# A change to a kernel

A Trainium2 kernel in raw Bass. Each change is traced through the code before it is run; then its result is given, and at the end why.

## The inputs

The reference program's inputs, by name, type and shape:

~~~text
x: float32 [32, 100, 256]
ctx_1024: float32 [32, 361, 256]
mask_1x1xSxS2_ff0: float32 [1, 1, 100, 361]
mask_1xSxS2_bk1: bool [1, 100, 361]
mask_Bx1xSxS2_ff0: float32 [32, 1, 100, 361]
L0_xattn_position_encoding: float32 [1, 1024, 256]
L0_xattn_content_bias: float32 [16, 64]
L0_xattn_position_bias: float32 [16, 64]
L0_xattn_segment_encoding: float32 [2, 16, 64]
L0_xattn_segment_bias: float32 [16, 64]
L0_xattn_Wq: float32 [256, 16, 64]
L0_xattn_Wk: float32 [256, 16, 64]
L0_xattn_Wv: float32 [256, 16, 64]
L0_xattn_Wr: float32 [256, 16, 64]
L0_xattn_Wo: float32 [256, 16, 64]
L0_xattn_ln1_gamma: float32 [256]
L0_xattn_ln1_beta: float32 [256]
L0_xattn_W1: float32 [256, 1024]
L0_xattn_b1: float32 [1024]
L0_xattn_W2: float32 [1024, 256]
L0_xattn_b2: float32 [256]
L0_xattn_ln2_gamma: float32 [256]
L0_xattn_ln2_beta: float32 [256]
L1_xattn_attn_norm_w: float32 [256]
L1_xattn_to_qkv_w: float32 [256, 3072]
L1_xattn_to_out_w: float32 [1024, 256]
L1_xattn_persist_mem: float32 [16, 16, 64]
L1_xattn_mem_pool_norm_w: float32 [256]
L1_xattn_to_mem_tokens_w: float32 [256, 256]
L1_xattn_ff_norm_w: float32 [256]
L1_xattn_ff_w1: float32 [256, 1364]
L1_xattn_ff_b1: float32 [1364]
L1_xattn_ff_w2: float32 [682, 256]
L1_xattn_ff_b2: float32 [256]
L2_xattn_ln1_w: float32 [256]
L2_xattn_ln2_w: float32 [256]
L2_xattn_Wq: float32 [256, 1024]
L2_xattn_Wk: float32 [256, 256]
L2_xattn_Wv: float32 [256, 256]
L2_xattn_Wo: float32 [1024, 256]
L2_xattn_Wgate: float32 [256, 1024]
L2_xattn_Wup: float32 [256, 1024]
L2_xattn_Wdown: float32 [1024, 256]
L3_xattn_wq: float32 [256, 256]
L3_xattn_wk: float32 [256, 256]
L3_xattn_wv: float32 [256, 256]
L3_xattn_wo: float32 [256, 256]
L3_xattn_bo: float32 [256]
L3_xattn_gq: float32 [256]
L3_xattn_gkv: float32 [256]
~~~

## The kernel

This version passes the check below. Parts that the changes do not touch are left out, as marked.

~~~python
from contextlib import ExitStack
import numpy as np
import concourse.bass as bass
from concourse import mybir
F32 = mybir.dt.float32
F32R = mybir.dt.float32r
U8 = mybir.dt.uint8
ALU = mybir.AluOpType
ACT = mybir.ActivationFunctionType
AX = mybir.AxisListType
B, T, C, H = 32, 100, 361, 256
P = 128
KT = H // P
CT = 121
# ... lines 15 to 18 left out
UH = 8
UNITS = 2 * B
NEG = -1e30
class Signal:
    def __init__(self, nc, name, window, per, full, by=1):
        self.sem = nc.alloc_semaphore(name)
        self.window, self.per, self.full, self.by = window, per, full, by
    def at(self, u, i=None):
        i = self.per - 1 if i is None else i
        first, last = self.window
        if isinstance(u, int):
            before = self.per * max(0, min(u - 1, last) - first + 1)
            return self.by * (before + (i + 1 if first <= u <= last else 0))
        before = self.per * (self.full - first)
        return u * (self.per * self.by) + self.by * (before - self.full * self.per + i + 1)
def runs(window, u):
    return not isinstance(u, int) or window[0] <= u <= window[1]
def starts(u):
    return isinstance(u, int) and u == -1
def row(ap, i):
    if isinstance(i, int):
        return ap[i]
    names = " ".join(f"d{k}" for k in range(1, len(ap.shape)))
    rest = tuple(slice(None) for _ in ap.shape[1:])
# ... lines 43 to 47 left out
    def __init__(self, n, d, keys, key_tiles, aux, banks, at=None):
        self.n, self.d = n, d
        self.keys = keys
        self.key_tiles = key_tiles
        self.sw = key_tiles[-1][0] + key_tiles[-1][1]
        self.ncols = keys + keys % 2
        self.aux = aux
        self.banks = banks
        self.at = at or {}
        self.ot = UH * d // P
WIDE = [(0, CT), (CT, CT), (2 * CT, CT)]
LAYERS = [
    Layer(0, 64, C, WIDE,
          {(0, 0): "Q", (0, 1): "V", (1, 0): "T", (1, 1): "V", (2, 0): "W", (2, 1): "V", (3, 0): "G", (3, 1): "G", (4, 0): "GK",
           (4, 1): "G", (5, 0): "GK", (5, 1): "G", (6, 0): "K", (6, 1): "G", (7, 0): "K", (7, 1): "G"},
          {"K": [0, 2], "V": [0, 2], "Q": [1], "T": [1], "W": [1], "G": [1]}, {"Q_own": 0, "Q_position": 1, "Q_content": 5}),
    Layer(1, 64, T + 32, [(0, T), (T, 32)],
          {(0, 0): "Q", (1, 0): "K", (2, 1): "V", (3, 1): "T", (5, 0): "W"},
          {"Q": [0], "V": [2], "W": [1], "K": [1], "T": [0]}, {"Q_sum": 3, "K_sum": 4}),
    Layer(2, 64, C, WIDE,
          {(0, 0): "Q", (1, 0): "K", (2, 1): "V", (3, 1): "T", (5, 0): "W"},
          {"Q": [0], "V": [2], "W": [1], "K": [1], "T": [0]},
          {"Q_sum": 3, "K_sum": 4, "Q_hi": 4, "K_hi": 5, "Q_lo": 5, "K_lo": 6}),
    Layer(3, 16, C, WIDE,
          {(0, 0): "Q", (1, 0): "K", (2, 0): "K", (3, 0): "V", (4, 0): "T", (5, 1): "W"},
          {"Q": [0], "K": [1, 2], "V": [0], "T": [1], "W": [2]}),
]
AUX_WINDOW = {"Q": W_N, "K": W_N, "G": W_N, "V": W_A, "T": W_O, "W": W_O}
def attention(nc, ctx, L, W, io):
    n = L.n
    def sb(name, shape, dt=F32):
        return ctx.enter_context(nc.sbuf_tensor(f"a{n}_{name}", shape, dt))
    def sig(name, window, per, by=1):
        return Signal(nc, f"a{n}_{name}", window, per, A_FULL, by)
    S = [sb(f"scores{p}", [T, UH, L.sw]) for p in range(2)]
    V = [sb(f"values{p}", [CT, len(L.key_tiles), UH, L.d]) for p in range(2)]
    PT = [sb(f"probsT{p}", [P, len(L.key_tiles) * T]) for p in range(2)]
# ... lines 85 to 90 left out
    xres = sb("residual", [T, H])
    Yacc, Yout = sb("yacc", [T, H]), sb("yout", [T, H])
# ... lines 93 to 129 left out
    setup = nc.alloc_semaphore(f"a{n}_setup")
    extras = nc.alloc_semaphore(f"a{n}_extras")
    sp_gate = nc.alloc_semaphore(f"a{n}_sp_gate")
    gate = nc.alloc_semaphore(f"a{n}_gate")
# ... lines 134 to 147 left out
    batch_sem = {k: nc.alloc_semaphore(f"a{n}_{k}") for k in ("xT_in", "res_in", "y_out", "ctxK_in", "ctxV_in")}
    if n == 0:
# ... lines 150 to 155 left out
        split_hi = nc.alloc_semaphore("a0_split_hi")
        split_lo = nc.alloc_semaphore("a0_split_lo")
# ... lines 158 to 165 left out
    if n == 1:
        vx_in = [nc.alloc_semaphore(f"a1_vx{p}") for p in range(2)]
        kx_done = sig("kx_done", W_N, 1)
    if n == 2:
        m_in = [nc.alloc_semaphore(f"a2_mask{p}") for p in range(2)]
# ... lines 171 to 179 left out
    for m, (_, k) in enumerate(flat):
# ... lines 181 to 210 left out
    def _(pe):
# ... lines 212 to 285 left out
                pe.wait_ge(done["T"].sem, done["T"].at(u))
# ... lines 287 to 290 left out
        def scores(u, par, i):
# ... lines 292 to 296 left out
            if n == 0:
# ... lines 298 to 300 left out
                if i % 2 == 0:
                    pe.wait_ge(done["K"].sem, done["K"].at(u - 1, i // 2))
# ... lines 303 to 306 left out
                    pe.wait_ge(roped["Q"].sem, roped["Q"].at(u - 1))
                    pe.wait_ge(roped["K"].sem, roped["K"].at(u - 1))
# ... lines 309 to 314 left out
                    pe.wait_ge(done["K"].sem, done["K"].at(u - 1))
# ... lines 316 to 320 left out
                    pe.wait_ge(done["Q"].sem, done["Q"].at(u - 1))
                if i % 4 == 0:
                    pe.wait_ge(done["K"].sem, done["K"].at(u - 1, i // 4))
# ... lines 324 to 340 left out
        def weigh(u, j, par, i):
# ... lines 342 to 344 left out
                pe.wait_ge(done["V"].sem, done["V"].at(u - 1))
# ... lines 346 to 349 left out
            last = len(L.key_tiles) - 1
# ... lines 351 to 358 left out
        def step(u, j, par):
            if starts(u):
                pe.wait_ge(setup, 1)
                if n == 1:
                    pe.wait_ge(extras, 32)
            for i in range(UH):
                if runs(W_A, u):
                    scores(u, par, i)
                products(u, j, par, i, 0)
                if runs(W_W, u):
                    transposes(u, par, i)
                    if i > 0:
                        weigh(u, j, par, i - 1)
                products(u, j, par, i, 1)
            if runs(W_W, u):
                weigh(u, j, par, UH - 1)
        loop(pe, step)
    @block.vector
    def _(dve):
        def rope(u, par, k, m):
            _, _, bank = order[m]
            npar = 1 - par
            tile, swapped, cosb = (qf, qsw, qcos) if k == "Q" else ((Kn if n == 1 else kf), ksw, kcos)
            wide = n == 1 or k == "Q"
# ... lines 383 to 406 left out
                dve.wait_ge(done["K"].sem, done["K"].at(u - 1))
# ... lines 408 to 415 left out
            dve.wait_ge(roped["Q"].sem, roped["Q"].at(u))
# ... lines 417 to 426 left out
            dve.wait_ge(roped["K"].sem, roped["K"].at(u))
# ... lines 428 to 430 left out
                              ALU.subtract).then_inc(done["K"].sem, 1)
# ... lines 432 to 436 left out
                dve.wait_ge(aux_mm["Q"].sem, aux_mm["Q"].at(u))
# ... lines 438 to 446 left out
                   .then_inc(done["Q"].sem, 1)
# ... lines 448 to 452 left out
                    dve.wait_ge(done["Q"].sem, done["Q"].at(u))
# ... lines 454 to 459 left out
                                  Kst[npar][64:128, 2 * i + 1, :].bitcast(F32), ALU.subtract).then_inc(done["K"].sem, 1)
# ... lines 461 to 463 left out
                                         ALU.mult, ALU.add).then_inc(done["K"].sem, 1)
# ... lines 465 to 467 left out
                                         Qh[npar][:, :, :].bitcast(F32), ALU.mult, ALU.subtract).then_inc(done["Q"].sem, 1)
# ... lines 469 to 472 left out
                dve.wait_ge(aux_mm["W"].sem, aux_mm["W"].at(u))
                if par == 0:
                    dve.wait_ge(batch_sem["res_in"], 16 * (j - 1) + 16)
                    dve.tensor_tensor(Yacc[:, :], src[0:T, 0:H], xres[:, :], ALU.add).then_inc(done["W"].sem, 1)
                else:
                    dve.wait_ge(done["W"].sem, done["W"].at(u - 1))
                    dve.wait_ge(batch_sem["y_out"], 16 * (j - 1))
                    dve.tensor_tensor(Yout[:, :], src[0:T, 0:H], Yacc[:, :], ALU.add).then_inc(done["W"].sem, 1)
        def score(u, j, par, i):
# ... lines 482 to 495 left out
            add = {0: dst, 1: W["mask"][:, :] if n == 1 else None, 2: mask[par][:, :] if n == 2 else None}[n]
# ... lines 497 to 521 left out
                dve.wait_ge(aux_mm["T"].sem, aux_mm["T"].at(u))
# ... lines 523 to 549 left out
        def step(u, j, par):
            for i in range(UH):
                if runs(W_A, u):
                    score(u, j, par, i)
                evacuate_part(u, j, par, i, 0)
                if runs(W_W, u):
                    if i % 2 == 0:
                        move_even(u, i)
                evacuate_part(u, j, par, i, 1)
                if n in (1, 2) and runs(W_N, u):
                    for k in "QK":
                        if L.at[f"{k}_sum"] == i:
                            rope_sum(u, j, par, k)
                    if L.at.get("Q_lo") == i:
                        queries_low(u, par)
                    if L.at.get("K_lo") == i:
                        keys_low(u, par)
            if runs(W_A, u):
                exp_bias(u, par)
            if runs(W_W, u):
                normalise(u, par)
        loop(dve, step)
    @block.scalar
    def _(act):
# ... lines 574 to 586 left out
                act.wait_ge(aux_mm["K"].sem, aux_mm["K"].at(u, i))
# ... lines 588 to 592 left out
                act.wait_ge(aux_mm["K"].sem, aux_mm["K"].at(u, i))
                act.wait_ge(done["K"].sem, done["K"].at(u - 1, i))
# ... lines 595 to 598 left out
                act.wait_ge(aux_mm["Q"].sem, aux_mm["Q"].at(u))
# ... lines 600 to 615 left out
                act.wait_ge(aux_mm["V"].sem, aux_mm["V"].at(u, i))
# ... lines 617 to 625 left out
                    act.copy(dst, sv).then_inc(done["V"].sem, 1)
# ... lines 627 to 630 left out
                    ins.then_inc(done["V"].sem, 1)
# ... lines 632 to 635 left out
                    ins.then_inc(done["V"].sem, 1)
            if k == "T":
                act.wait_ge(aux_mm["T"].sem, aux_mm["T"].at(u))
                act.wait_ge(aux_mm["W"].sem, aux_mm["W"].at(u - 1))
                act.copy(OTs[:, :], src[:, 0:L.ot * T]).then_inc(done["T"].sem, 1)
# ... lines 641 to 657 left out
            act.wait_ge(roped["Q"].sem, roped["Q"].at(u))
# ... lines 659 to 664 left out
            act.wait_ge(roped["K"].sem, roped["K"].at(u))
# ... lines 666 to 681 left out
        def step(u, j, par):
            if starts(u):
                act.wait_ge(setup, 1)
                if n == 0:
                    split(-1)
            if runs(W_W, u):
                softmax(u, par, 0)
            for i in range(UH):
                if runs(W_W, u) and i + 1 < UH:
                    softmax(u, par, i + 1)
                if n == 0 and i == 3 and par == 1 and runs((0, UNITS - 3), u):
                    act.wait_ge(aux_mm["V"].sem, aux_mm["V"].at(u))
                    split(j)
                evacuate_part(u, j, par, i, 0)
                if runs(W_W, u) and i % 2 == 1:
                    move_odd(u, i)
                evacuate_part(u, j, par, i, 1)
                if runs(W_N, u):
                    if L.at.get("Q_own") == i:
                        queries_own(u)
                    for s, stage in enumerate(("Q_position", "Q_content")):
                        if L.at.get(stage) == i:
                            queries_twice(u, par, s)
                    if L.at.get("Q_hi") == i:
                        queries_high(u, par)
                    if L.at.get("K_hi") == i:
                        keys_high(u, par)
        loop(act, step)
    @block.gpsimd
    def _(pool):
        def add_mask(u, par, g):
            pool.wait_ge(b_in[g].sem, b_in[g].at(u))
            s = S[1 - par][:, 4 * g:4 * g + 4, 0:C]
            pool.tensor_tensor(s, s, W["cmask"][:, None, :].to_broadcast([T, 4, C]), ALU.add).then_inc(b_add[g].sem, 1)
        def step(u, j, par):
            if n == 0:
                if starts(u):
                    pool.wait_ge(setup, 1)
                if runs(W_N, u):
                    for s, (full, own, lo) in enumerate(((qpf, qpo, Lp), (qcf, qco, Lc[1 - par]))):
# ... lines 722 to 726 left out
                        pool.tensor_tensor(lo[:, :, :], full[:, :, :], own[:, :, :].bitcast(F32), ALU.subtract).then_inc(qlo.sem, 1)
# ... lines 728 to 735 left out
            if n in (1, 2) and runs(W_N, u):
                if starts(u):
                    pool.wait_ge(setup, 1)
                for k in "QK":
# ... lines 740 to 746 left out
                    pool.tensor_tensor(t, t, sv, ALU.mult).then_inc(sind[k].sem, 1)
# ... lines 748 to 750 left out
    def _(sp):
# ... lines 752 to 755 left out
        def step(u, j, par):
# ... lines 757 to 779 left out
                sp.wait_ge(done["W"].sem, done["W"].at(u - 1))
                sp.dma_start(xres[:, :], src).then_inc(batch_sem["res_in"], 16)
            if par == 0 and runs((0, UNITS - 4), u):
                ctx_next, xT_next = ctx_src(j + 1) if n != 1 else None, xT_src(j + 1)
                last = aux_mm["K"] if n == 1 else aux_mm["Q"]
                sp.wait_ge(last.sem, last.at(u))
# ... lines 786 to 789 left out
                if n >= 2:
                    sp.wait_ge(aux_mm["K"].sem, aux_mm["K"].at(u))
                    load_ctx(cK, ctx_next, batch_sem["ctxK_in"])
            if par == 1 and n >= 1 and runs((0, UNITS - 3), u):
                src = xT_src(j + 1) if n == 1 else ctx_src(j + 1)
                sp.wait_ge(aux_mm["V"].sem, aux_mm["V"].at(u))
# ... lines 796 to 801 left out
                sp.wait_ge(done["W"].sem, done["W"].at(u))
                sp.dma_start(dst, Yout[:, :]).then_inc(batch_sem["y_out"], 16)
            if n == 0 and runs(W_N, u):
                for g in range(2):
                    sp.wait_ge(b_in[g].sem, b_in[g].at(u - 1))
                    sp.sem_inc(sp_gate, 1)
# ... lines 808 to 810 left out
                    if runs(W_W, u):
                        sp.sem_inc(sp_gate, 1)
# ... lines 813 to 818 left out
def context_pass(nc, ctx, ident, io):
    def sb(name, shape, dt=F32):
        return ctx.enter_context(nc.sbuf_tensor(f"c_{name}", shape, dt))
    EVERY = (0, B - 1)
    FULL = 2
    def sig(name, per, by=1):
        return Signal(nc, f"c_{name}", EVERY, per, FULL, by)
# ... lines 826 to 833 left out
    setup = nc.alloc_semaphore("c_setup")
    loaded = [nc.alloc_semaphore(f"c_in{p}") for p in range(2)]
    stored = [nc.alloc_semaphore(f"c_out{p}") for p in range(2)]
    gate = nc.alloc_semaphore("c_gate")
    m_out = nc.alloc_semaphore("c_means_out")
# ... lines 839 to 849 left out
    def _(sp):
# ... lines 851 to 867 left out
    def _(dve):
# ... lines 869 to 873 left out
        def step(b, j, p):
            dve.wait_ge(loaded[p], 32 * j + 32)
            for t in range(NCT):
                ins = dve.bn_stats(bn[:, t, :], X[p][:, t, :])
            ins.then_inc(stats.sem, 1)
            dve.wait_ge(stats.sem, stats.at(b))
            dve.sem_inc(gate, 1)
            for t in range(NCT):
                ins = dve.bn_aggr(mv[:, t, :], bn[:, t, :])
            ins.then_inc(aggr.sem, 1)
            dve.wait_ge(aggr.sem, aggr.at(b))
            dve.tensor_tensor(ms2[:, :], mv[:, :, 0], mv[:, :, 0], ALU.mult).then_inc(mean2.sem, 1)
            dve.wait_ge(mean2.sem, mean2.at(b))
            dve.wait_ge(rooted.sem, rooted.at(b - 1))
            dve.tensor_tensor(ms[:, :], ms2[:, :], mv[:, :, 1], ALU.add).then_inc(meansq.sem, 1)
            dve.wait_ge(rooted.sem, rooted.at(b))
            dve.reciprocal(rs[:, :], sd[:, :]).then_inc(inv.sem, 1)
            dve.wait_ge(inv.sem, inv.at(b))
            dve.wait_ge(summed.sem, summed.at(b))
            for t in range(NCT):
                ins = dve.tensor_scalar(X[p][:, t, :], X[p][:, t, :], rs[:, t:t + 1], None, ALU.mult)
            ins.then_inc(scaled.sem, 1)
            dve.wait_ge(turned.sem, turned.at(b, 0))
            if not isinstance(b, int) or b >= 2:
                dve.wait_ge(stored[p], 16 * j)
            dve.tensor_copy(XT[p][:, 0, :], ps[2 * p][:, 0:CP]).then_inc(moved.sem, 1)
            at = slice(b, b + 1) if isinstance(b, int) else bass.ds(b, 1)
            dve.tensor_copy(means[:, :, at].rearrange("p k a -> p (k a)"), ps[4][:, 0:2 * KT:2]).then_inc(mcopied.sem, 1)
        loop(dve, step)
    @block.scalar
    def _(act):
        act.wait_ge(setup, 1)
        def step(b, j, p):
            dst = row(io["ctxnT"], b).rearrange("(k p) c -> p k c", k=KT)
            act.wait_ge(meansq.sem, meansq.at(b))
            act.wait_ge(inv.sem, inv.at(b - 1))
            act.activation(sd[:, :], ms[:, :], ACT.Sqrt, bias=eps[0:CT, 0:1]).then_inc(rooted.sem, 1)
            act.wait_ge(moved.sem, moved.at(b, 0))
            act.wait_ge(turned.sem, turned.at(b, 1))
            if not isinstance(b, int) or b >= 2:
                act.wait_ge(stored[p], 16 * j)
            act.copy(XT[p][:, 1, :], ps[2 * p + 1][:, 0:CP]).then_inc(moved.sem, 1)
            act.wait_ge(moved.sem, moved.at(b))
            act.dma_start(dst, XT[p][:, :, :]).then_inc(stored[p], 16)
        loop(act, step)
    @block.tensor
    def _(pe):
        pe.wait_ge(setup, 1)
        def step(b, j, p):
            pe.wait_ge(loaded[p], 32 * j + 32)
            pe.wait_ge(mcopied.sem, mcopied.at(b - 1))
            for k in range(KT):
                for t in range(NCT):
                    mm = pe.matmul(ps[4][:, 2 * k:2 * k + 2], X[p][:, t, k * P:(k + 1) * P], ones[:, :], start=(t == 0), stop=(t == NCT - 1))
            mm.then_inc(summed.sem, 1)
            pe.wait_ge(scaled.sem, scaled.at(b))
            pe.wait_ge(moved.sem, moved.at(b - 2))
            for k in range(KT):
                for t in range(NCT):
                    mm = pe.transpose(ps[2 * p + k][:, t * CT:(t + 1) * CT], X[p][:, t, k * P:(k + 1) * P], ident[0:CT, 0:CT])
                mm.then_inc(turned.sem, 1)
        loop(pe, step)
GB = 4
NG = B // GB
# ... lines 938 to 943 stand in the diff
    def sb(name, shape, dt=F32):
# ... lines 945 to 956 stand in the diff
    ZT = sb("zT", [P, KT, GT])
    hf = [sb(f"hidden{p}", [P, GT]) for p in range(2)]
    sg = [sb(f"silu{p}", [P, GT]) for p in range(2)]
    Hh, Hl = sb("h_hi", [P, NF, GT], F32R), sb("h_lo", [P, NF, GT], F32R)
    st = {k: {"bn": sb(f"{k}_bn", [T, GB, 6]), "mv": sb(f"{k}_mv", [T, GB, 2]), "m2": sb(f"{k}_m2", [T, GB]),
              "v": sb(f"{k}_v", [T, GB]), "sd": sb(f"{k}_sd", [T, GB]), "rs": sb(f"{k}_rs", [T, GB])} for k in ("pre", "post", "next")}
# ... lines 963 to 972 stand in the diff
        norms["post"] = F_POST
    N = {k: {s: sig(f"{k}_{s}", w, 1) for s in ("bn", "mv", "m2", "v", "sd", "rs", "out", "g", "b")} for k, w in norms.items()}
    p_mm, p_hi, p_lo = sig("p_mm", F_PRE, KT), sig("p_hi", F_PRE, KT), sig("p_lo", F_PRE, KT)
    q_mm, q_done = sig("q_mm", F_POST, KT), sig("q_done", F_POST, KT)
    h_mm, h_act, h_val = sig("h_mm", F_MID, NF), sig("h_act", F_MID, NF), sig("h_val", F_MID, NF)
    h_hi, h_lo = sig("h_hi", F_MID, NF), sig("h_lo", F_MID, NF)
    o_mm, o_done = sig("o_mm", F_MID, GB), sig("o_done", F_MID, GB)
    resid, base, gbase = sig("resid", F_PRE, 1), sig("base", F_PRE, 1), sig("zg", F_POST, 1)
    zg2 = sig("zg2", F_POST, 1)
# ... lines 982 to 1003 stand in the diff
                    for g, bank in enumerate(banks):
                        c0 = g * W["f"] + f0
                        for k in range(KT):
                            for a, (wi, xi) in enumerate(((0, 0), (0, 1), (1, 0))):
# ... lines 1008 to 1038 stand in the diff
        for c, e in enumerate((eps_pre, eps_post, eps_next)):
            dve.memset(epst[:, c:c + 1], e)
        dve.drain().then_inc(setup, 1)
        def norm(s, k, src, dst, centred):
            a, g = st[k], N[k]
            for t in range(GB):
                ins = dve.bn_stats(a["bn"][:, t, :], src[:, t, :])
            ins.then_inc(g["bn"].sem, 1)
            dve.wait_ge(g["bn"].sem, g["bn"].at(s))
            dve.sem_inc(gate, 1)
            for t in range(GB):
                ins = dve.bn_aggr(a["mv"][:, t, :], a["bn"][:, t, :])
            ins.then_inc(g["mv"].sem, 1)
            dve.wait_ge(g["mv"].sem, g["mv"].at(s))
            dve.tensor_tensor(a["m2"][:, :], a["mv"][:, :, 0], a["mv"][:, :, 0], ALU.mult).then_inc(g["m2"].sem, 1)
            dve.wait_ge(g["m2"].sem, g["m2"].at(s))
            if centred:
                dve.tensor_copy(a["v"][:, :], a["mv"][:, :, 1]).then_inc(g["v"].sem, 1)
            else:
                dve.tensor_tensor(a["v"][:, :], a["m2"][:, :], a["mv"][:, :, 1], ALU.add).then_inc(g["v"].sem, 1)
            dve.wait_ge(g["sd"].sem, g["sd"].at(s))
            dve.reciprocal(a["rs"][:, :], a["sd"][:, :]).then_inc(g["rs"].sem, 1)
            dve.wait_ge(g["rs"].sem, g["rs"].at(s))
            for t in range(GB):
                if centred:
                    ins = dve.tensor_scalar(dst[:, t, :], src[:, t, :], a["mv"][:, t, 0:1], a["rs"][:, t:t + 1], ALU.subtract, ALU.mult)
# ... lines 1065 to 1119 stand in the diff
        act.wait_ge(setup, 1)
        def root(s, k):
            c = ("pre", "post", "next").index(k)
# ... lines 1123 to 1229 stand in the diff
    loaded = nc.alloc_semaphore(f"{name}_loaded")
    scaled = nc.alloc_semaphore(f"{name}_scaled")
    high = nc.alloc_semaphore(f"{name}_high")
    with nc.Block() as block:
        @block.sync
        def _(sp):
            for dst, src in loads:
                sp.dma_start(dst, src).then_inc(loaded, 16)
            sp.wait_ge(loaded, 16 * len(loads))
        @block.vector
        def _(dve):
            dve.wait_ge(loaded, 16 * len(loads))
            for src, dst, gain in scales:
                for k in range(src.shape[1]):
                    ins = dve.tensor_scalar(dst[:, k, :], src[:, k, :], gain[:, k:k + 1], None, ALU.mult)
# ... lines 1245 to 1247 left out
            for q, (full, hi, lo) in enumerate(splits):
                dve.wait_ge(high, q + 1)
                dve.tensor_tensor(lo, full, hi.bitcast(F32), ALU.subtract)
        @block.scalar
        def _(act):
# ... lines 1253 to 1255 left out
            for full, hi, lo in splits:
                act.copy(hi, full).then_inc(high, 1)
# ... lines 1258 to 1269 left out
def setup_layer0(nc, ctx, io):
    W = tiles(nc, ctx, "w0", {
        "wq": (P, KT, 1024), "wk": ("pair", P, KT, 1024), "wv": ("pair", P, KT, 1024), "wo": (P, 8, H),
        "we": (P, KT, 2, 2 * UH), "ce": (1, 2, 2 * UH), "ones": (1, P), "pb": (P, 8), "cb": (P, 8),
        "segm": (T, NR), "cmask": (T, C), "ident": (P, P)})
# ... lines 1275 to 1281 left out
    with ExitStack() as tmp:
# ... lines 1283 to 1286 left out
        loaded, zeroed, sflt = (nc.alloc_semaphore(f"t0_{k}") for k in ("loaded", "zeroed", "seg_float"))
        dz, dsk, dld = (nc.alloc_semaphore(f"t0_{k}") for k in ("seg_cleared", "seg_skewed", "seg_back"))
        r_mm, r_hi, r_lo = (nc.alloc_semaphore(f"t0_{k}") for k in ("r_mm", "r_hi", "r_lo"))
        e_mm = nc.alloc_semaphore("t0_e_mm")
# ... lines 1291 to 1294 left out
        with nc.Block() as block:
            @block.sync
            def _(sp):
# ... lines 1298 to 1309 left out
            def _(dve):
# ... lines 1311 to 1317 left out
                for q in range(8):
# ... lines 1319 to 1321 left out
                    dve.tensor_tensor(W["rst"][0:64, odd, :], src[64:128, 0:NR], W["rst"][64:128, odd, :].bitcast(F32),
                                      ALU.subtract).then_inc(r_lo, 1)
            @block.scalar
            def _(act):
                for q in range(8):
                    act.wait_ge(r_mm, q + 1)
                    act.copy(W["rst"][0:64, 2 * q, :], ps[q % 2][0:64, 0:NR])
                    act.copy(W["rst"][64:128, 2 * q + 1, :], ps[q % 2][64:128, 0:NR]).then_inc(r_hi, 1)
# ... lines 1330 to 1339 left out
            def _(pe):
# ... lines 1341 to 1354 left out
def setup_layer1(nc, ctx, io):
    W = tiles(nc, ctx, "w1", {
        "wq": (P, KT, 1024), "wk": (P, KT, 1024), "wv": (P, KT, 1024), "wo": (P, 8, H), "ident": (P, P), "gain": (P, KT),
        "cosq": (P, T), "sinq": (P, T), "cosk": (P, T), "sink": (P, T), "mask": (T, T + 32),
        "memk": (P, B, 8), "perk": (P, 8, 16)})
    with ExitStack() as tmp:
# ... lines 1361 to 1365 left out
        s = {k: nc.alloc_semaphore(f"t1_{k}") for k in names}
# ... lines 1367 to 1372 left out
        with nc.Block() as block:
            @block.sync
            def _(sp):
# ... lines 1376 to 1381 left out
            def _(dve):
                dve.memset(t["avg"][:, :], 1.0 / H)
                dve.memset(t["eps"][:, :], 1.1920929e-07)
                dve.drain().then_inc(s["ready"], 1)
                dve.wait_ge(s["loaded"], 16 * len(loads))
                dve.tensor_tensor(t["sq"][:, :, :], t["means"][:, :, :], t["means"][:, :, :], ALU.mult).then_inc(s["squared"], 1)
# ... lines 1388 to 1400 left out
            def _(act):
                act.wait_ge(s["ready"], 1)
                act.wait_ge(s["ms_mm"], 1)
                act.activation(t["sd"][:, :], ps[0][:, 0:B], ACT.Sqrt, bias=t["eps"][:, 0:1]).then_inc(s["rooted"], 1)
                act.wait_ge(s["tok_mm"], KT)
                for k in range(KT):
                    act.copy(t["tok"][:, k, :], ps[1][:, k * B:(k + 1) * B]).then_inc(s["tok_sb"], 1)
                act.wait_ge(s["kv_mm"], 1)
                act.copy(W["memk"][:, :, :].rearrange("p b t -> p t b"), ps[2][:, 0:8 * B].rearrange("p (t b) -> p t b", t=8))
                for g in range(2):
                    act.wait_ge(s["kv_mm"], 2 + g)
                    act.copy(t["memv"][:, g * 512:(g + 1) * 512], ps[3 + g][0:B, :]).then_inc(s["v_sb"], 1)
            @block.tensor
            def _(pe):
                pe.wait_ge(s["ready"], 1)
# ... lines 1416 to 1438 left out
    W = tiles(nc, ctx, "w2", {
        "wq": (P, KT, 1024), "wk": (P, KT, H), "wv": (P, KT, H), "wo": (P, 8, H), "ident": (P, P), "gain": (P, KT),
        "cosq": (P, T), "sinq": (P, T), "cosk": (P, C), "sink": (P, C)})
# ... lines 1442 to 1449 left out
    W = tiles(nc, ctx, "w3", {
        "wq": (P, KT, 512), "wk": (P, KT, 512), "wv": (P, KT, H), "wo": (P, KT, H), "ident": (P, P), "gq": (P, KT), "gkv": (P, KT),
        "neg": (P, 1)})
# ... lines 1453 to 1458 left out
F_TILES = {0: [(k * P, P) for k in range(8)], 1: [(k * P, P) for k in range(5)] + [(640, 42)], 2: [(k * P, P) for k in range(8)]}
def setup_feed_forward(nc, ctx, n, io):
    ftiles = F_TILES[n]
    NF, width = len(ftiles), ftiles[-1][0] + ftiles[-1][1]
# ... lines 1463 to 1466 left out
    W = tiles(nc, ctx, f"wf{n}", shapes)
# ... lines 1468 to 1477 left out
        for f, (f0, fn) in enumerate(ftiles):
# ... lines 1479 to 1494 left out
        for f, (f0, fn) in enumerate(ftiles):
# ... lines 1496 to 1500 left out
def program(nc, io):
# ... lines 1502 to 1509 left out
    io = dict(io, means=means, memv=memv, segscr=segscr)
    with nc.cleanup_on_exit(), ExitStack() as ctx:
        ident = ctx.enter_context(nc.sbuf_tensor("c_ident", [P, P], F32))
        prepare(nc, "sc", [(ident[:, :], io["ident"])])
        context_pass(nc, ctx, ident, dict(ctx=io["ctx"], ctxnT=ctxnT, means=means))
# ... lines 1515 to 1520 left out
    for n, L in enumerate(LAYERS):
# ... lines 1522 to 1524 left out
        if n < 3:
            with nc.cleanup_on_exit(), ExitStack() as ctx:
                W, ftiles = setup_feed_forward(nc, ctx, n, io)
                feed_forward(nc, ctx, n, W["ident"], W, dict(y=y, x_next=x[n], xT_next=xT[n]), *guards[n], ftiles)
# ... lines 1529 to 1574 left out
    io = {k[3:]: nc.dram_tensor(k, v.shape, _mybir.dt.from_np(v.dtype), kind="ExternalInput").ap() for k, v in arrays.items()}
# ... lines 1576 to 1578 left out
~~~

## The check

Each version is built for the chip and then run in the instruction-level simulator with its race detector on. The run must end, and the outputs must be finite and agree with the reference within bounds. A version can fail by a data race, a semaphore race, a deadlock, NaN or inf, wrong values, a read of memory that it has not written, or a refusal by the build. The simulator fills memory that was never written with NaN and refuses most reads of bytes that still belong to an earlier tile.

## Change 1, to the kernel above

~~~diff
--- before.py
+++ after.py
@@ -938,6 +938,7 @@
 GT = GB * T
 F_PRE, F_MID, F_POST = (-1, NG - 2), (0, NG - 1), (1, NG)
 F_FULL = 2
+NORM_AT = {0: {"post": 1, "pre": 4, "next": 7}, 1: {"next": 4, "pre": 5}, 2: {"next": 6, "pre": 7}}
 def feed_forward(nc, ctx, n, ident, W, io, eps_pre, eps_post, eps_next, ftiles):
     gated = n != 0
     NF = len(ftiles)
@@ -945,12 +946,12 @@
         return ctx.enter_context(nc.sbuf_tensor(f"f{n}_{name}", shape, dt))
     def sig(name, window, per, by=1):
         return Signal(nc, f"f{n}_{name}", window, per, F_FULL, by)
-    Yin = sb("y", [T, GB, H])
+    Yin = [sb(f"y{p}", [T, GB, H]) for p in range(2)]
     Xn = sb("norm", [T, GB, H])
     Xs = sb("affine", [T, GB, H])
     XT = [sb(f"xT_{k}", [P, KT, GT], F32R) for k in ("hi", "lo")]
-    R = sb("resid", [T, GB, H])
-    Z = sb("z", [T, GB, H])
+    R = [sb(f"resid{p}", [T, GB, H]) for p in range(2)]
+    Z = [sb(f"z{p}", [T, GB, H]) for p in range(2)]
     Zn, Zs = sb("znorm", [T, GB, H]), sb("zaffine", [T, GB, H])
     Zx = sb("znext", [T, GB, H])
     Zg = sb("zgain", [T, GB, H])
@@ -963,10 +964,11 @@
     epst = sb("eps", [P, 3])
     ps = [ctx.enter_context(nc.psum_tensor(f"f{n}_ps{k}", [P, 512], F32)) for k in range(8)]
     hb, fb, tb = ps[0:4], ps[4:6], ps[6:8]
+    norm_at = NORM_AT[n]
     setup = nc.alloc_semaphore(f"f{n}_setup")
-    gate, pool_gate = (nc.alloc_semaphore(f"f{n}_{k}") for k in ("gate", "pool_gate"))
-    y_in = sig("y_in", F_PRE, 1, 16)
-    z_out = sig("z_out", F_POST, 1, 16)
+    gate, pool_gate, sp_gate = (nc.alloc_semaphore(f"f{n}_{k}") for k in ("gate", "pool_gate", "sp_gate"))
+    y_in = [nc.alloc_semaphore(f"f{n}_y_in{p}") for p in range(2)]
+    z_out = [sig("z_out", F_POST, 1, 16)]
     zt_out = [sig(f"zt_out{k}", F_POST, 1, 16) for k in range(KT)]
     norms = {"pre": F_PRE, "next": F_POST}
     if n == 0:
@@ -982,22 +984,35 @@
     block = ctx.enter_context(nc.Block())
     def loop(e, step):
         for s in range(-1, F_FULL):
-            step(s)
-        with e.Fori(F_FULL, NG - 1) as s:
-            step(s)
-        for s in range(NG - 1, NG + 1):
-            step(s)
+            step(s, s // 2, s % 2)
+        with e.Fori(F_FULL // 2, NG // 2 - 1) as j:
+            step(2 * j, j, 0)
+            step(2 * j + 1, j, 1)
+        for s in range(NG - 2, NG + 1):
+            step(s, s // 2, s % 2)
+    def norms_here(f, s, root=False):
+        return [k for k, at in norm_at.items() if f == (min(at + 1, NF) if root else at) and runs(norms[k], s)]
     wide = lambda ap: ap[:, None, :].to_broadcast([T, GB, H])
     pre_in = Xs if n == 0 else Xn
     @block.tensor
     def _(pe):
-        def step(s):
+        def output(s, t):
+            pe.wait_ge(o_done.sem, o_done.at(s, t - 2) if t >= 2 else o_done.at(s - 1, GB - 2 + t))
+            for f, (f0, fn) in enumerate(ftiles):
+                if t == 0:
+                    pe.wait_ge(h_lo.sem, h_lo.at(s, f))
+                for a, (hh, wi) in enumerate(((Hh, 0), (Hh, 1), (Hl, 0))):
+                    mm = pe.matmul(fb[t % 2][0:T, 0:H], hh[0:fn, f, t * T:(t + 1) * T], W["w2"][wi][0:fn, f, :],
+                                   start=(f == 0 and a == 0), stop=(f == NF - 1 and a == 2))
+            mm.then_inc(o_mm.sem, 1)
+        def step(s, j, p):
             if isinstance(s, int) and s == -1:
                 pe.wait_ge(setup, 1)
             if runs(F_MID, s):
                 for f, (f0, fn) in enumerate(ftiles):
                     if f == 0:
                         pe.wait_ge(p_lo.sem, p_lo.at(s - 1))
+                        pe.wait_ge(q_done.sem, q_done.at(s - 1))
                     banks = [hb[(2 * f) % 4], hb[(2 * f + 1) % 4]] if gated else [hb[f % 4]]
                     back = 2 if gated else 4
                     pe.wait_ge(h_val.sem, h_val.at(s, f - back) if f >= back else h_val.at(s - 1, NF - back + f))
@@ -1008,31 +1023,26 @@
                                 mm = pe.matmul(bank[0:fn, 0:GT], W["w1"][wi][:, k, c0:c0 + fn], XT[xi][:, k, :],
                                                start=(k == 0 and a == 0), stop=(k == KT - 1 and a == 2))
                     mm.then_inc(h_mm.sem, 1)
+                output(s, 0)
+                output(s, 1)
+            if runs(F_POST, s):
+                pe.wait_ge(N["next"]["out"].sem, N["next"]["out"].at(s))
+                pe.wait_ge(h_val.sem, h_val.at(s))
+                for k in range(KT):
+                    for t in range(GB):
+                        mm = pe.transpose(hb[k][:, t * T:(t + 1) * T], Zx[:, t, k * P:(k + 1) * P], ident[0:T, 0:T])
+                    mm.then_inc(q_mm.sem, 1)
             if runs(F_PRE, s):
                 last = N["pre"]["b"] if n == 0 else N["pre"]["out"]
                 pe.wait_ge(last.sem, last.at(s))
-                pe.wait_ge(q_done.sem, q_done.at(s - 1))
+                pe.wait_ge(p_lo.sem, p_lo.at(s - 1))
                 for k in range(KT):
                     for t in range(GB):
                         mm = pe.transpose(tb[k][:, t * T:(t + 1) * T], pre_in[:, t, k * P:(k + 1) * P], ident[0:T, 0:T])
                     mm.then_inc(p_mm.sem, 1)
             if runs(F_MID, s):
-                for t in range(GB):
-                    pe.wait_ge(o_done.sem, o_done.at(s, t - 2) if t >= 2 else o_done.at(s - 1, GB - 2 + t))
-                    for f, (f0, fn) in enumerate(ftiles):
-                        if t == 0:
-                            pe.wait_ge(h_lo.sem, h_lo.at(s, f))
-                        for a, (hh, wi) in enumerate(((Hh, 0), (Hh, 1), (Hl, 0))):
-                            mm = pe.matmul(fb[t % 2][0:T, 0:H], hh[0:fn, f, t * T:(t + 1) * T], W["w2"][wi][0:fn, f, :],
-                                           start=(f == 0 and a == 0), stop=(f == NF - 1 and a == 2))
-                    mm.then_inc(o_mm.sem, 1)
-            if runs(F_POST, s):
-                pe.wait_ge(N["next"]["out"].sem, N["next"]["out"].at(s))
-                pe.wait_ge(p_lo.sem, p_lo.at(s))
-                for k in range(KT):
-                    for t in range(GB):
-                        mm = pe.transpose(tb[k][:, t * T:(t + 1) * T], Zx[:, t, k * P:(k + 1) * P], ident[0:T, 0:T])
-                    mm.then_inc(q_mm.sem, 1)
+                output(s, 2)
+                output(s, 3)
         loop(pe, step)
     @block.vector
     def _(dve):
@@ -1065,55 +1075,70 @@
                 else:
                     ins = dve.tensor_scalar(dst[:, t, :], src[:, t, :], a["rs"][:, t:t + 1], None, ALU.mult)
             ins.then_inc(g["out"].sem, 1)
-        def step(s):
-            if runs(F_PRE, s):
-                dve.wait_ge(y_in.sem, y_in.at(s))
+        def hidden(s, f):
+            f0, fn = ftiles[f]
+            dve.wait_ge(h_act.sem, h_act.at(s, f))
+            if gated:
+                dve.wait_ge(h_mm.sem, h_mm.at(s, f))
+                dve.wait_ge(h_hi.sem, h_hi.at(s, f - 2) if f >= 2 else h_hi.at(s - 1, NF - 2 + f))
+                dve.wait_ge(h_lo.sem, h_lo.at(s, f - 2) if f >= 2 else h_lo.at(s - 1, NF - 2 + f))
+                dve.scalar_tensor_tensor(hf[f % 2][0:fn, :], hb[(2 * f) % 4][0:fn, 0:GT], W["b1"][0:fn, f:f + 1],
+                                         sg[f % 2][0:fn, :], ALU.add, ALU.mult).then_inc(h_val.sem, 1)
+                dve.wait_ge(h_val.sem, h_val.at(s, f))
+            if f == 0:
+                dve.wait_ge(o_mm.sem, o_mm.at(s - 1))
+            dve.tensor_copy(Hh[0:fn, f, :], hf[f % 2][0:fn, :]).then_inc(h_hi.sem, 1)
+            dve.wait_ge(h_hi.sem, h_hi.at(s, f))
+            dve.tensor_tensor(Hl[0:fn, f, :], hf[f % 2][0:fn, :], Hh[0:fn, f, :].bitcast(F32), ALU.subtract).then_inc(h_lo.sem, 1)
+        def one_norm(s, j, p, k):
+            if k == "pre":
+                dve.wait_ge(y_in[1 - p], 16 * (j + 1 + p))
                 if n == 0:
                     dve.wait_ge(N["pre"]["g"].sem, N["pre"]["g"].at(s - 1))
                 else:
                     dve.wait_ge(p_mm.sem, p_mm.at(s - 1))
-                norm(s, "pre", Yin, Xn, n == 0)
+                norm(s, "pre", Yin[1 - p], Xn, n == 0)
+                return
+            dve.wait_ge(o_done.sem, o_done.at(s - 1))
+            if k == "post":
+                dve.wait_ge(N["post"]["g"].sem, N["post"]["g"].at(s - 1))
+                norm(s, "post", Z[1 - p], Zn, True)
+                return
+            if n == 0:
+                dve.wait_ge(N["post"]["b"].sem, N["post"]["b"].at(s))
+            dve.wait_ge(q_mm.sem, q_mm.at(s - 1))
+            if n == 2:
+                dve.wait_ge(gbase.sem, gbase.at(s - 1))
+            norm(s, "next", Zs if n == 0 else Z[1 - p], Zx, False)
+        def norm_after(s, j, p, f):
+            for k in norms_here(f, s):
+                one_norm(s, j, p, k)
+        def output(s, p, t):
+            dve.wait_ge(o_mm.sem, o_mm.at(s, t))
+            if t == 0:
+                dve.wait_ge(resid.sem, resid.at(s - 1))
+                last = N["post" if n == 0 else "next"]["out"]
+                dve.wait_ge(last.sem, last.at(s - 1))
+                if n == 1:
+                    dve.wait_ge(z_out[0].sem, z_out[0].at(s - 1))
+            dve.tensor_tensor(Z[p][:, t, :], fb[t % 2][0:T, 0:H], R[p][:, t, :], ALU.add).then_inc(o_done.sem, 1)
+        def step(s, j, p):
+            for f in range(NF):
+                if runs(F_MID, s):
+                    hidden(s, f)
+                norm_after(s, j, p, f)
             if runs(F_MID, s):
-                for f, (f0, fn) in enumerate(ftiles):
-                    dve.wait_ge(h_act.sem, h_act.at(s, f))
-                    if gated:
-                        dve.wait_ge(h_mm.sem, h_mm.at(s, f))
-                        dve.wait_ge(h_hi.sem, h_hi.at(s, f - 2) if f >= 2 else h_hi.at(s - 1, NF - 2 + f))
-                        dve.wait_ge(h_lo.sem, h_lo.at(s, f - 2) if f >= 2 else h_lo.at(s - 1, NF - 2 + f))
-                        dve.scalar_tensor_tensor(hf[f % 2][0:fn, :], hb[(2 * f) % 4][0:fn, 0:GT], W["b1"][0:fn, f:f + 1],
-                                                 sg[f % 2][0:fn, :], ALU.add, ALU.mult).then_inc(h_val.sem, 1)
-                        dve.wait_ge(h_val.sem, h_val.at(s, f))
-                    if f == 0:
-                        dve.wait_ge(o_mm.sem, o_mm.at(s - 1))
-                    dve.tensor_copy(Hh[0:fn, f, :], hf[f % 2][0:fn, :]).then_inc(h_hi.sem, 1)
-                    dve.wait_ge(h_hi.sem, h_hi.at(s, f))
-                    dve.tensor_tensor(Hl[0:fn, f, :], hf[f % 2][0:fn, :], Hh[0:fn, f, :].bitcast(F32), ALU.subtract).then_inc(h_lo.sem, 1)
+                output(s, p, 0)
+            norm_after(s, j, p, NF)
+            if runs(F_MID, s):
+                output(s, p, 1)
             if runs(F_PRE, s):
                 for k in range(KT):
                     dve.wait_ge(p_hi.sem, p_hi.at(s, k))
                     dve.tensor_tensor(XT[1][:, k, :], tb[k][:, 0:GT], XT[0][:, k, :].bitcast(F32), ALU.subtract).then_inc(p_lo.sem, 1)
-            if runs(F_POST, s):
-                dve.wait_ge(o_done.sem, o_done.at(s - 1))
-                if n == 0:
-                    dve.wait_ge(N["post"]["g"].sem, N["post"]["g"].at(s - 1))
-                    norm(s, "post", Z, Zn, True)
-                    dve.wait_ge(N["post"]["b"].sem, N["post"]["b"].at(s))
-                dve.wait_ge(q_mm.sem, q_mm.at(s - 1))
-                if n == 2:
-                    dve.wait_ge(gbase.sem, gbase.at(s - 1))
-                norm(s, "next", Zs if n == 0 else Z, Zx, False)
             if runs(F_MID, s):
-                for t in range(GB):
-                    dve.wait_ge(o_mm.sem, o_mm.at(s, t))
-                    if t == 0:
-                        dve.wait_ge(resid.sem, resid.at(s - 1))
-                        if n == 0:
-                            dve.wait_ge(N["post"]["out"].sem, N["post"]["out"].at(s))
-                        else:
-                            dve.wait_ge(N["next"]["out"].sem, N["next"]["out"].at(s))
-                        if n == 1:
-                            dve.wait_ge(z_out.sem, z_out.at(s))
-                    dve.tensor_tensor(Z[:, t, :], fb[t % 2][0:T, 0:H], R[:, t, :], ALU.add).then_inc(o_done.sem, 1)
+                output(s, p, 2)
+                output(s, p, 3)
         loop(dve, step)
     @block.scalar
     def _(act):
@@ -1123,107 +1148,111 @@
             act.wait_ge(N[k]["v"].sem, N[k]["v"].at(s))
             act.wait_ge(N[k]["rs"].sem, N[k]["rs"].at(s - 1))
             act.activation(st[k]["sd"][:, :], st[k]["v"][:, :], ACT.Sqrt, bias=epst[0:T, c:c + 1]).then_inc(N[k]["sd"].sem, 1)
-        def step(s):
-            if runs(F_PRE, s):
-                root(s, "pre")
-            if runs(F_MID, s):
-                for f, (f0, fn) in enumerate(ftiles):
-                    act.wait_ge(h_mm.sem, h_mm.at(s, f))
-                    if gated:
-                        act.wait_ge(h_val.sem, h_val.at(s, f - 2) if f >= 2 else h_val.at(s - 1, NF - 2 + f))
-                        act.activation(sg[f % 2][0:fn, :], hb[(2 * f + 1) % 4][0:fn, 0:GT], ACT.Silu, bias=W["bg"][0:fn, f:f + 1])\
-                           .then_inc(h_act.sem, 1)
-                    else:
-                        act.wait_ge(h_lo.sem, h_lo.at(s, f - 2) if f >= 2 else h_lo.at(s - 1, NF - 2 + f))
-                        act.activation(hf[f % 2][0:fn, :], hb[f % 4][0:fn, 0:GT], ACT.Relu, bias=W["b1"][0:fn, f:f + 1])\
-                           .then_inc(h_act.sem, 1)
-                        act.wait_ge(h_act.sem, h_act.at(s, f))
-                        act.sem_inc(h_val.sem, 1)
+        def hidden(s, f):
+            f0, fn = ftiles[f]
+            act.wait_ge(h_mm.sem, h_mm.at(s, f))
+            if gated:
+                act.wait_ge(h_val.sem, h_val.at(s, f - 2) if f >= 2 else h_val.at(s - 1, NF - 2 + f))
+                act.activation(sg[f % 2][0:fn, :], hb[(2 * f + 1) % 4][0:fn, 0:GT], ACT.Silu, bias=W["bg"][0:fn, f:f + 1])\
+                   .then_inc(h_act.sem, 1)
+            else:
+                act.wait_ge(h_lo.sem, h_lo.at(s, f - 2) if f >= 2 else h_lo.at(s - 1, NF - 2 + f))
+                act.activation(hf[f % 2][0:fn, :], hb[f % 4][0:fn, 0:GT], ACT.Relu, bias=W["b1"][0:fn, f:f + 1])\
+                   .then_inc(h_act.sem, 1)
+                act.wait_ge(h_act.sem, h_act.at(s, f))
+                act.sem_inc(h_val.sem, 1)
+        def step(s, j, p):
+            for f in range(NF):
+                if runs(F_MID, s):
+                    hidden(s, f)
+                for k in norms_here(f, s, True):
+                    root(s, k)
+            for k in norms_here(NF, s, True):
+                root(s, k)
+            if runs(F_POST, s):
+                for k in range(KT):
+                    act.wait_ge(q_mm.sem, q_mm.at(s, k))
+                    act.wait_ge(zt_out[k].sem, zt_out[k].at(s - 1))
+                    act.copy(ZT[:, k, :], hb[k][:, 0:GT]).then_inc(q_done.sem, 1)
             if runs(F_PRE, s):
                 for k in range(KT):
                     act.wait_ge(p_mm.sem, p_mm.at(s, k))
                     if k == 0:
                         act.wait_ge(h_mm.sem, h_mm.at(s))
                     act.copy(XT[0][:, k, :], tb[k][:, 0:GT]).then_inc(p_hi.sem, 1)
-            if runs(F_POST, s):
-                if n == 0:
-                    root(s, "post")
-                root(s, "next")
-                for k in range(KT):
-                    act.wait_ge(q_mm.sem, q_mm.at(s, k))
-                    act.wait_ge(zt_out[k].sem, zt_out[k].at(s - 1))
-                    act.copy(ZT[:, k, :], tb[k][:, 0:GT]).then_inc(q_done.sem, 1)
         loop(act, step)
     @block.gpsimd
     def _(pool):
-        def step(s):
-            if runs(F_PRE, s):
-                if n == 0:
-                    g = N["pre"]
-                    pool.wait_ge(g["out"].sem, g["out"].at(s))
-                    pool.tensor_tensor(Xn[:, :, :], Xn[:, :, :], wide(W["gamma1"]), ALU.mult).then_inc(base.sem, 1)
-                    pool.wait_ge(base.sem, base.at(s))
-                    pool.wait_ge(p_mm.sem, p_mm.at(s - 1))
-                    pool.wait_ge(resid.sem, resid.at(s - 1))
-                    pool.tensor_tensor(Xs[:, :, :], Xn[:, :, :], wide(W["beta1"]), ALU.add).then_inc(g["b"].sem, 1)
-                    pool.wait_ge(g["b"].sem, g["b"].at(s))
-                    pool.sem_inc(g["g"].sem, 1)
+        def step(s, j, p):
             if runs(F_POST, s) and n == 0:
                 g = N["post"]
                 pool.wait_ge(g["out"].sem, g["out"].at(s))
                 pool.tensor_tensor(Zn[:, :, :], Zn[:, :, :], wide(W["gamma2"]), ALU.mult).then_inc(gbase.sem, 1)
                 pool.wait_ge(gbase.sem, gbase.at(s))
-                pool.wait_ge(z_out.sem, z_out.at(s - 1))
+                pool.wait_ge(z_out[0].sem, z_out[0].at(s - 1))
                 pool.wait_ge(N["next"]["out"].sem, N["next"]["out"].at(s - 1))
                 pool.tensor_tensor(Zs[:, :, :], Zn[:, :, :], wide(W["beta2"]), ALU.add).then_inc(g["b"].sem, 1)
                 pool.wait_ge(g["b"].sem, g["b"].at(s))
                 pool.sem_inc(g["g"].sem, 1)
+            if runs(F_PRE, s) and n == 0:
+                g = N["pre"]
+                pool.wait_ge(g["out"].sem, g["out"].at(s))
+                pool.tensor_tensor(Xn[:, :, :], Xn[:, :, :], wide(W["gamma1"]), ALU.mult).then_inc(base.sem, 1)
+                pool.wait_ge(base.sem, base.at(s))
+                pool.wait_ge(p_mm.sem, p_mm.at(s - 1))
+                pool.wait_ge(resid.sem, resid.at(s - 1))
+                pool.tensor_tensor(Xs[:, :, :], Xn[:, :, :], wide(W["beta1"]), ALU.add).then_inc(g["b"].sem, 1)
+                pool.wait_ge(g["b"].sem, g["b"].at(s))
+                pool.sem_inc(g["g"].sem, 1)
             if runs(F_POST, s) and n == 2:
                 pool.wait_ge(N["next"]["out"].sem, N["next"]["out"].at(s))
-                pool.wait_ge(z_out.sem, z_out.at(s - 1))
+                pool.wait_ge(z_out[0].sem, z_out[0].at(s - 1))
                 pool.tensor_tensor(Zg[:, :, :], Zx[:, :, :], wide(W["gq"]), ALU.mult).then_inc(gbase.sem, 1)
                 pool.wait_ge(gbase.sem, gbase.at(s))
                 pool.tensor_tensor(Zg[:, :, :], Zg[:, :, :], wide(W["bo"]), ALU.add).then_inc(zg2.sem, 1)
             if runs(F_PRE, s):
-                if n == 0:
-                    src = Xs
-                    pool.wait_ge(o_done.sem, o_done.at(s))
-                else:
-                    src = Yin
-                    pool.wait_ge(o_done.sem, o_done.at(s))
-                    pool.wait_ge(y_in.sem, y_in.at(s))
+                src = Xs if n == 0 else Yin[1 - p]
+                if n != 0:
+                    pool.wait_ge(y_in[1 - p], 16 * (j + 1 + p))
+                pool.wait_ge(o_done.sem, o_done.at(s - 1))
                 pool.sem_inc(pool_gate, 1)
                 if n == 2:
-                    pool.tensor_copy(R[:, :, :], src[:, :, :]).then_inc(resid.sem, 1)
+                    pool.tensor_copy(R[1 - p][:, :, :], src[:, :, :]).then_inc(resid.sem, 1)
                 else:
-                    pool.tensor_tensor(R[:, :, :], src[:, :, :], wide(W["b2"]), ALU.add).then_inc(resid.sem, 1)
+                    pool.tensor_tensor(R[1 - p][:, :, :], src[:, :, :], wide(W["b2"]), ALU.add).then_inc(resid.sem, 1)
         loop(pool, step)
     @block.sync
     def _(sp):
         def group(ap, s):
             return row(ap.rearrange("(g t) p h -> g p t h", t=GB), s)
-        def step(s):
-            if runs(F_PRE, s):
-                src = group(io["y"], s + 1)
+        def step(s, j, p):
+            if isinstance(s, int) and s == -1:
+                for g in range(2):
+                    sp.dma_start(Yin[g][:, :, :], group(io["y"], g)).then_inc(y_in[g], 16)
+            if runs((0, NG - 3), s):
+                src = group(io["y"], s + 2)
                 last = N["pre"]["out"]
                 sp.wait_ge(last.sem, last.at(s - 1))
                 if n != 0:
+                    sp.sem_inc(sp_gate, 1)
                     sp.wait_ge(resid.sem, resid.at(s - 1))
-                sp.dma_start(Yin[:, :, :], src).then_inc(y_in.sem, 16)
+                sp.dma_start(Yin[p][:, :, :], src).then_inc(y_in[p], 16)
             if runs(F_POST, s):
                 dst = group(io["x_next"], s - 1)
                 dstT = row(io["xT_next"].rearrange("(g t) (k p) q -> g p k t q", t=GB, k=KT), s - 1)
-                zsrc, zr = {0: (Zs, N["post"]["b"] if n == 0 else None), 1: (Z, None), 2: (Zg, zg2)}[n]
                 if n == 1:
                     sp.wait_ge(o_done.sem, o_done.at(s - 1))
+                    sp.dma_start(dst, Z[1 - p][:, :, :]).then_inc(z_out[0].sem, 16)
                 else:
-                    sp.wait_ge(zr.sem, zr.at(s))
-                sp.dma_start(dst, zsrc[:, :, :]).then_inc(z_out.sem, 16)
+                    ready = N["post"]["b"] if n == 0 else zg2
+                    sp.wait_ge(ready.sem, ready.at(s))
+                    sp.dma_start(dst, (Zs if n == 0 else Zg)[:, :, :]).then_inc(z_out[0].sem, 16)
                 sp.wait_ge(q_done.sem, q_done.at(s))
-                sp.dma_start(dstT[:, 0], ZT[:, 0, :].rearrange("p (t q) -> p t q", t=GB)).then_inc(zt_out[0].sem, 16)
-                sp.dma_start(dstT[:, 1], ZT[:, 1, :].rearrange("p (t q) -> p t q", t=GB)).then_inc(zt_out[1].sem, 16)
+                for k in range(KT):
+                    sp.dma_start(dstT[:, k], ZT[:, k, :].rearrange("p (t q) -> p t q", t=GB)).then_inc(zt_out[k].sem, 16)
         loop(sp, step)
-        sp.wait_ge(z_out.sem, z_out.at(NG))
+        for z in z_out:
+            sp.wait_ge(z.sem, z.at(NG))
         for k in range(KT):
             sp.wait_ge(zt_out[k].sem, zt_out[k].at(NG))
 def prepare(nc, name, loads, scales=(), splits=()):
~~~

### Trace

1. Hunks in order.
- `NORM_AT` is new: positions of the norms per layer.
- `Yin`, `R`, `Z` become pairs, three more [T, 4, 256] F32 tiles.
- `sp_gate` is added; `y_in` becomes two plain semaphores; `z_out` becomes a list of one Signal.
- `loop` now passes s, j, p and unrolls the dynamic loop by two.
- PE: `output` is split as t=0,1 and t=2,3; the Zx transposes move from `tb` to `hb`.
- DVE: `hidden`, `one_norm` and `output` are interleaved.
- ACT: roots are interleaved, ZT is copied from `hb`.
- Pool: post goes before pre, R[1-p] is written, `y_in[1-p]` is awaited.
- SP: two loads at s=-1, then loads of group s+2; z store from Z[1-p], Zs or Zg; final wait over `z_out`.

2. Loop. NG=32/4=8. Plain s are -1, 0, 1; Fori j=1..3 gives s=2..5; then 6, 7, 8. All ten steps appear once. Python gives s=-1 j=-1, p=1. `Signal.at` with a symbolic 2j counts s·per plus an offset, consistent with full=2. Loads run for s=0..5, groups 2..7, so the dynamic steps lie inside that window.

3. Does `y_in` count right? At s=-1 pre waits `y_in[0]` for 16·(-1+1+1)=16; at s=0 `y_in[1]` for 16; at s=1 `y_in[0]` for 32, filled by the load at s=0 into Yin[0]; at s=6 (j=3, p=0) `y_in[1]` for 64, the fourth load there. Could a later load add to the same semaphore early? The load at s waits `pre.out.at(s-1)`, whose norm already passed the wait on `y_in[p]`, and for n != 0 also `resid.at(s-1)`, behind Pool's wait. Each parity has one load in flight; the overwrite of Yin[p] is behind both readers. This closes.

4. Can a norm starve on its root? DVE runs post after f=1 for n=0; ACT runs that root after `hidden(s, 2)`, which needs h_lo(s,0) and h_mm(s,2), both available before DVE blocks. pre at 4 pairs with root after f=5, needing h_lo(s,3) and h_val(s,1). next at 7 pairs with `min(8, 8)`, reached by `norms_here(NF, s, True)`. For n=1, NF=6, next at 4 has root after f=5: Silu needs h_val(s,3), and that matmul needs h_val(s,3) too, both past. pre at 5 has its root at 6. For n=2 the roots are at 7 and 8. No cycle there.

5. Tail order. PE takes output 0, 1, next transposes, pre transposes, output 2, 3. DVE finishes all norms, then takes output 0, 1, XT low, output 2, 3. Next transposes need `next.out(s)`, issued before DVE's output 0. `output(s, 2)` needs o_done(s,0), given by DVE before it waits p_hi. ACT takes q_mm, then p_mm, the PE's order. Pool's pre needs resid(s-1), which needs o_done(s-2). For n=0 next waits `post.b(s)`, produced first on Pool. No wait faces itself.

6. PSUM. `hb[0:2]` receive transposes after `h_val.at(s)`; for gated layers the DVE value follows h_act, so Silu's reads are covered. Hidden of s+1 waits `q_done.at(s)`. `tb` waits p_lo(s-1), which follows p_hi. `fb[t % 2]` is guarded by o_done two outputs back. The Trainium skill's PSUM page asks for separation per bank and quadrant; these waits give it.

7. R and Z. Pool at s writes R[1-p] after o_done(s-1), whose adds read that same tile; DVE reads R[p] after resid(s-1). Z[p] is rewritten at s after `post.out` or `next.out` of s-1, the last norm on that tile. For n=1 the store also reads Z: the store at s-1 reads Z[1-p'] = Z[p], so `z_out[0].at(s-1)` is the right count, if it means what it says.

8. Does that count mean store s-1 has finished? For n=1 SP does `sp.wait_ge(o_done.sem, o_done.at(s - 1))` and then a store with `.then_inc(z_out[0].sem, 16)`. The wait is in DVE's `output(s, p, 0)`. Take s=2: DVE waits for 16, meant for store 1. Store 2 is issued after o_done(1). o_done(1) was preceded by DVE's wait `z_out.at(0)`, which is 0. So store 2 may start with store 1 unfinished.

9. Is another line between them? After store 1, SP waits q_done(1), issues zt stores, then at step 2 waits pre.out(1) and resid(1), then o_done(1). None depends on `z_out`: q_done needs zt_out of the step before, the norms and R do not wait on `z_out` for n=1. DVE's wait at s=2 stands after hidden(2) and the norms, so store 2 can already be in flight. In the middle, s=4: the wait is for 48; store 4 follows o_done(3), which is behind only `z_out.at(2)`=32. Stores 3 and 4 can both fill 33..48.

10. Removed ordering: before, DVE waited `z_out.at(s)` ahead of o_done(s), so store s+1 was always behind store s. That is now one step looser while a single semaphore remains. The Trainium skill's DMA page says each engine's increment lands separately and that two transfers in flight on one semaphore can satisfy the earlier one's wait with the later one's counts; issue on the same queue does not order completion.

11. Same test on the rest. n=0: Pool waits `z_out[0].at(s-1)` before `post.b`, and the store follows b; one in flight. n=2: Pool waits likewise before Zg. zt_out[k]: ACT waits s-1 before q_done(s). Only n=1 has two in flight.

12. Space grows by 3·4096 = 12 KiB per partition; the weights are partly unseen, so no total is formed. The new operands keep the same kinds: Pool touches SBUF only.

13. Weighing: deadlock, PSUM and the other buffers close. The n=1 wait on `z_out[0]` can be met by increments of two different stores, with a possible overwrite of Z[p] under store s-1 as its consequence. This lack of order holds on every schedule the detector can consider. The forecast is a semaphore race on `f1_z_out`.

Verdict before the run: it fails with a semaphore race (chance of passing: 7 in 100).

### Result

The version failed with a semaphore race.

~~~text
SemaphoreRace: DVE (I-11191) waits for semaphore $109 f1_z_out >= 16, which can be met by SP (I-11948) (incremented it to 16) and also by SP (I-11982) (incremented it to 32): on hardware the wait may pass after either.
~~~

## Trying a fix

Steps 8 to 10 found it. The DVE wait for `f1_z_out >= 16` is the one at s=2 in `output(s, p, 0)`, meant for store 1. SP's stores 1 and 2 bring the semaphore to 16 and 32. Each Z tile needs its own count.

~~~diff
--- before.py
+++ after.py
@@ -969,5 +969,5 @@
     gate, pool_gate, sp_gate = (nc.alloc_semaphore(f"f{n}_{k}") for k in ("gate", "pool_gate", "sp_gate"))
     y_in = [nc.alloc_semaphore(f"f{n}_y_in{p}") for p in range(2)]
-    z_out = [sig("z_out", F_POST, 1, 16)]
+    z_out = [sig(f"z_out{g}", F_POST, 1, 16) for g in range(2 if n == 1 else 1)]
     zt_out = [sig(f"zt_out{k}", F_POST, 1, 16) for k in range(KT)]
     norms = {"pre": F_PRE, "next": F_POST}
@@ -1114,5 +1114,5 @@
             for k in norms_here(f, s):
                 one_norm(s, j, p, k)
-        def output(s, p, t):
+        def output(s, j, p, t):
             dve.wait_ge(o_mm.sem, o_mm.at(s, t))
             if t == 0:
@@ -1121,5 +1121,5 @@
                 dve.wait_ge(last.sem, last.at(s - 1))
                 if n == 1:
-                    dve.wait_ge(z_out[0].sem, z_out[0].at(s - 1))
+                    dve.wait_ge(z_out[p].sem, 16 * j)
             dve.tensor_tensor(Z[p][:, t, :], fb[t % 2][0:T, 0:H], R[p][:, t, :], ALU.add).then_inc(o_done.sem, 1)
         def step(s, j, p):
@@ -1129,8 +1129,8 @@
                 norm_after(s, j, p, f)
             if runs(F_MID, s):
-                output(s, p, 0)
+                output(s, j, p, 0)
             norm_after(s, j, p, NF)
             if runs(F_MID, s):
-                output(s, p, 1)
+                output(s, j, p, 1)
             if runs(F_PRE, s):
                 for k in range(KT):
@@ -1138,6 +1138,6 @@
                     dve.tensor_tensor(XT[1][:, k, :], tb[k][:, 0:GT], XT[0][:, k, :].bitcast(F32), ALU.subtract).then_inc(p_lo.sem, 1)
             if runs(F_MID, s):
-                output(s, p, 2)
-                output(s, p, 3)
+                output(s, j, p, 2)
+                output(s, j, p, 3)
         loop(dve, step)
     @block.scalar
@@ -1243,5 +1243,5 @@
                 if n == 1:
                     sp.wait_ge(o_done.sem, o_done.at(s - 1))
-                    sp.dma_start(dst, Z[1 - p][:, :, :]).then_inc(z_out[0].sem, 16)
+                    sp.dma_start(dst, Z[1 - p][:, :, :]).then_inc(z_out[1 - p].sem, 16)
                 else:
                     ready = N["post"]["b"] if n == 0 else zg2
@@ -1253,5 +1253,5 @@
         loop(sp, step)
         for z in z_out:
-            sp.wait_ge(z.sem, z.at(NG))
+            sp.wait_ge(z.sem, 16 * NG // len(z_out))
         for k in range(KT):
             sp.wait_ge(zt_out[k].sem, zt_out[k].at(NG))
~~~

Before s=2j or 2j+1, exactly j stores have used Z[p], so `16 * j` is exact; `output` now receives j. The next store on that semaphore is at s+1, behind o_done(s) and so behind the wait. Eight stores split four and four, making the final waits 64 each; layers 0 and 2 keep 128. One semaphore is added. The main remaining risk is another fault that this message hid. Chance of passing: 88 in 100.

The patched version passed the check.

The pass bears out the shared count as the fault, though no chip ran the patched version. The patch cures it: each Z tile's rewrite waits on that tile's own stores. It gives up nothing of the change, stores of the two tiles may still overlap, and it costs one semaphore. "Each Z tile needs its own count" is too strong: one count would also serve if each store waited for the one before. No other printed place needs mending.

## Why change 1 failed

A wait for at least a count is safe against an uncounted increment ordered after the wait, or after the increments that it counted. The next store had neither order. The Trainium skill's DMA page gives the ground: engines post their increments separately. Before the change, DVE's `z_out.at(s)` ahead of the adds kept stores serial. On a chip DVE could overwrite Z[0] under store 1 (not run).

The trace in hindsight. The forecast was right. Step 8 decided it, with step 9 ruling out another order and step 10 naming the lost one; the numbers 16, 32 and 48 in steps 8 and 9 recount.

Step 2 is false in "Fori j=1..3": `e.Fori(F_FULL // 2, NG // 2 - 1)` is Fori(1, 3), whose trips are j=1 and j=2; its s=2..5 is right.

Step 12 rested on left-out weights; the message shows that the failing version was built, so space is settled. The patched version leaves the norm positions of all three layers alone, so its pass supports steps 4 and 5.

To carry over. When double-buffering a tile lets the wait before its rewrite slip one step, recheck a single completion semaphore shared by the stores: each increment that a wait does not count must be ordered after that wait or after the increments that it counts, or go to another semaphore.
